# A change to a kernel

A Trainium2 kernel in raw Bass. Each change is traced through the code before it is run; then its result is given, and at the end why.

## The inputs

The reference program's inputs, by name, type and shape:

~~~text
x: float32 [100000, 64]
src: int32 [50000]
dst: int32 [50000]
edge_attr_64: float32 [50000, 64]
L0_gnn_W1: float32 [64, 64]
L0_gnn_b1: float32 [64]
L0_gnn_W2: float32 [64, 64]
L0_gnn_b2: float32 [64]
L1_gnn_deg_hist: int32 [32]
L1_gnn_W_e: float32 [64, 64]
L1_gnn_b_e: float32 [64]
L1_gnn_W_pre: float32 [192, 64]
L1_gnn_b_pre: float32 [64]
L1_gnn_W_post: float32 [832, 64]
L1_gnn_b_post: float32 [64]
L1_gnn_W_lin: float32 [64, 64]
L1_gnn_b_lin: float32 [64]
~~~

## The kernel

This version passes the check below. Parts that the changes do not touch are left out, as marked.

~~~python
import concourse.bass as bass
from concourse import mybir
from contextlib import ExitStack
F32, BF16, I32, U32 = mybir.dt.float32, mybir.dt.bfloat16, mybir.dt.int32, mybir.dt.uint32
ALU = mybir.AluOpType
ACT = mybir.ActivationFunctionType
AX = mybir.AxisListType.X
N, E, D, P = 100000, 50000, 64, 128
TILES = 4
GROUP = TILES * P
GROUPS = -(-E // GROUP)
SLOTS = 4
LAST = divmod(GROUPS - 1, SLOTS)
LAG = 3
EP = GROUPS * GROUP
TAIL = (E - (GROUPS - 1) * GROUP) // TILES
DTAIL = (N - (2 * GROUPS - 1) * GROUP) // TILES
DEFAULT = EP
FAR = 1 << 20
LOW = -3.0e38
EPS = 1e-5
BINS = 32
assert GROUPS % SLOTS == 2 and LAG == SLOTS - 1 and 0 < DTAIL <= P and (E - (GROUPS - 1) * GROUP) % TILES == 0
def need(eng, sem, value):
    if not isinstance(value, int) or value > 0:
        eng.wait_ge(sem, value)
def settle(eng):
    eng.nop(nofuse=True)
class Order:
    def __init__(self, eng, sem, n):
        self.eng, self.sem, self.n = eng, sem, n
    def begin(self, turn):
        self.base, self.k = turn * self.n, 0
    def link(self, ins):
        ins.then_inc(self.sem, 1)
        self.k += 1
        self.eng.wait_ge(self.sem, self.base + self.k)
    def end(self):
        assert self.k == self.n, (self.k, self.n)
def turns(eng, step):
    for g in range(SLOTS + 1):
        step(*divmod(g, SLOTS))
    with eng.Fori(1, LAST[0]) as i:
        for s in range(1, SLOTS):
            step(i, s)
        step(i + 1, 0)
    step(*LAST)
def before(i, s, n=1):
    if s >= n:
        return i, s - n
    if isinstance(i, int) and i == 0:
        return None
    return i - 1, s - n + SLOTS
def uses(s):
    return len(range(s, GROUPS, SLOTS))
def gnn(nc, x, src, dst, edge_attr, W1, b1, W2, b2, deg_hist, W_e, b_e, W_pre, b_pre,
        W_post, b_post, W_lin, b_lin, out):
    with ExitStack() as ctx:
        def sb(name, shape, dt=F32):
            return ctx.enter_context(nc.sbuf_tensor(name, shape, dt))
        def sem(name):
            return ctx.enter_context(nc.semaphore(name))
        def each_slot(name):
            return [sem(f"{name}_{s}") for s in range(SLOTS)]
        slot_of = nc.dram_tensor("slot_of", (N, 1), I32).ap()
        hop1 = nc.dram_tensor("hop1", (EP + 1, D), F32).ap()
        hop2 = nc.dram_tensor("hop2", (EP + 1, D), F32).ap()
        xsrc_d = nc.dram_tensor("xsrc_d", (EP, D), F32).ap()
        slots_d = nc.dram_tensor("slots_d", (EP, 1), I32).ap()
        keep_d = nc.dram_tensor("keep_d", (1, EP), BF16).ap()
        low_d = nc.dram_tensor("low_d", (1, EP), BF16).ap()
        irec_d = nc.dram_tensor("irec_d", (EP, 2), I32).ap()
        gidx_d = nc.dram_tensor("gidx_d", (EP, 1), I32).ap()
        frec_d = nc.dram_tensor("frec_d", (EP, 3), F32).ap()
        R = GROUPS
# ... lines 76 to 78 left out
        keep = sb("keep", [R, GROUP])
# ... lines 80 to 95 left out
        ident = sb("ident", [P, P])
        eps_col = sb("eps_col", [P, 1])
        one_col = sb("one_col", [P, 1])
        sign = sb("sign", [P, 1])
# ... lines 100 to 114 left out
        bias2 = sb("bias2", [P, 1])
        sbias2 = sb("sbias2", [P, 1])
# ... lines 117 to 131 left out
        f_h = sb("f_h", [D + 1, 3 * D])
# ... lines 133 to 141 left out
        ps = ctx.enter_context(nc.psum_tensor("ps", [P, 8, 512], F32))
# ... lines 143 to 157 left out
        L = []
# ... lines 159 to 162 left out
            b["irec"] = [sb(n(f"irec{s}_"), [P, TILES, 2], I32) for s in range(SLOTS)]
            b["slots"] = [sb(n(f"slots{s}_"), [P, TILES], I32) for s in range(SLOTS)]
            b["keep"] = [sb(n(f"kp{s}_"), [D, GROUP], BF16) for s in range(SLOTS)]
            b["x8"] = [sb(n(f"x8{s}_"), [P, 2 * TILES, D]) for s in range(SLOTS)]
# ... lines 167 to 172 left out
            b["S"] = [sb(n(f"S{s}_"), [D + 1, GROUP]) for s in range(2)]
# ... lines 174 to 188 left out
        c["irec"] = [sb(f"irec3{s}", [P, TILES, 2], I32) for s in range(SLOTS)]
        c["frec"] = [sb(f"frec3{s}", [P, TILES, 3]) for s in range(SLOTS)]
        c["keep"] = [sb(f"keep3{s}", [P, GROUP], BF16) for s in range(SLOTS)]
        c["low"] = [sb(f"low3{s}", [P, GROUP], BF16) for s in range(SLOTS)]
        c["x8"] = L[0]["x8"]
        c["y8"] = [sb(f"y83{s}", [P, 2 * TILES, D]) for s in range(SLOTS)]
        c["x2"] = [sb(f"x23{s}", [P, 2 * TILES, D]) for s in range(2)]
        c["xc"] = sb("xc3", [P, 2 * TILES, D])
        c["sq"] = sb("sq3", [P, 2 * TILES, D])
        c["st"] = sb("st3", [P, 4, 2 * TILES])
        c["cat"] = [sb(f"cat3{s}", [P, TILES, 2 * D]) for s in range(2)]
        c["hd"] = [sb(f"hd3{s}", [P, TILES, D]) for s in range(2)]
        c["catT"] = sb("catT3", [P, GROUP])
        c["hdT"] = [sb(f"hdT3{s}", [D + 1, GROUP]) for s in range(2)]
        c["u1"] = sb("u13", [P, GROUP])
        c["u2"] = sb("u23", [P, GROUP])
        c["r1"] = [sb(f"r13{s}", [P, GROUP]) for s in range(2)]
        c["r2"] = [sb(f"r23{s}", [P, GROUP]) for s in range(2)]
        c["ms"] = sb("ms3", [P, TILES, 2 * D])
# ... lines 208 to 212 left out
        c["o1"] = sb("o13", [P, TILES, D])
        c["o"] = [sb(f"o3{s}", [P, TILES, D]) for s in range(SLOTS)]
        pCat, pC, pH, pR, pM = (ps[:, q, :] for q in range(5))
        pF = ps[:, 6:8, :].rearrange("p b (k n) -> p (b k) n", n=256)
        for t in ("idx_loaded", "target_loaded", "inputs_loaded", "ends_gathered",
                  "out_stored"):
            c[t] = each_slot(t + "_3")
        for t in ("summed", "rows_read", "sumsq_ready", "std_ready", "h_ready", "catT_done", "catT_ready", "msg_done", "hdT_done",
# ... lines 221 to 223 left out
        block = ctx.enter_context(nc.Block())
        def grp(ap, i, s, rows=P):
            if isinstance(i, int):
                r0 = (SLOTS * i + s) * GROUP
                return ap[r0:r0 + rows * TILES].rearrange("(p k) f -> p (k f)", k=TILES)
            return ap[bass.ds(i * (SLOTS * GROUP) + s * GROUP, rows * TILES)].rearrange("(p k) f -> p (k f)", k=TILES)
        def last(i, s):
            return isinstance(i, int) and (i, s) == LAST
        def dense_rows(ap, layer, i, s):
            full = not (layer == 2 and last(i, s))
            rows = P if full else DTAIL
            off = (layer - 1) * GROUPS * GROUP
            if isinstance(i, int):
                r0 = off + (SLOTS * i + s) * GROUP
                v = ap[r0:r0 + rows * TILES]
            else:
                v = ap[bass.ds(i * (SLOTS * GROUP) + s * GROUP + off, rows * TILES)]
            return v.rearrange("(p k) f -> p (k f)", k=TILES), rows
        def mask(ap, i, s, parts):
            if isinstance(i, int):
                v = ap[:, (SLOTS * i + s) * GROUP:(SLOTS * i + s + 1) * GROUP]
            else:
                v = ap[:, bass.ds(i * (SLOTS * GROUP) + s * GROUP, GROUP)]
            return v.to_broadcast([parts, GROUP])
# ... lines 248 to 268 left out
        MEAN, MIN, MAX, STD = range(4)
# ... lines 270 to 276 left out
        def _(sp):
# ... lines 278 to 289 left out
            for layer in (1, 2):
                b = L[layer - 1]
                def step(i, s):
                    rows = TAIL if last(i, s) else P
                    if layer == 1:
                        need(sp, b["rows_gathered"][s], 64 * i)
                        need(sp, b["slots_moved"][s], 64 * i)
                        settle(sp)
                        sp.dma_start(b["irec"][s][:, :, :].rearrange("p k f -> p (k f)"),
                                     grp(irec_d, i, s)).then_inc(b["idx_loaded"][s], 16)
                    else:
                        need(sp, b["slots_moved"][s], 64 * i)
                        settle(sp)
                    sp.dma_start(b["isrc"][s][0:rows, :], grp(src2, i, s, rows)).then_inc(b["idx_loaded"][s], 16)
                    need(sp, b["dense_stored"][s], 16 * i)
                    settle(sp)
                    v, r = dense_rows(x, layer, i, s)
                    sp.dma_start(b["x8"][s][0:r, TILES:2 * TILES, :].rearrange("p k f -> p (k f)"),
                                 v).then_inc(b["inputs_loaded"][s], 16)
                    need(sp, b["scanned"], (SLOTS * i + s) - SLOTS + 1)
                    settle(sp)
                    sp.dma_start(b["keep"][s][:, :], mask(keep_d, i, s, D)).then_inc(b["inputs_loaded"][s], 16)
                turns(sp, step)
            for s in range(SLOTS):
                sp.wait_ge(L[0]["rows_saved"][s], 16 * uses(s))
                sp.wait_ge(L[0]["dense_stored"][s], 16 * uses(s))
                sp.wait_ge(L[1]["rows_saved"][s], 16 * uses(s))
                sp.wait_ge(L[1]["hop_stored"][s], 16 * uses(s))
            sp.wait_ge(s_fready, 1)
            sp.dma_start(frec_d.rearrange("(r c) f -> r (c f)", c=GROUP),
                         frec_all[:, :, :].rearrange("r c f -> r (c f)")).then_inc(s_rec, 16)
            sp.wait_ge(s_rec, 80)
            def step3(i, s):
                need(sp, c["ends_gathered"][s], 128 * i)
                settle(sp)
                sp.dma_start(c["gidx"][s][:, :], grp(gidx_d, i, s)).then_inc(c["idx_loaded"][s], 16)
                sp.dma_start(c["slots"][s][:, :], grp(slots_d, i, s)).then_inc(c["idx_loaded"][s], 16)
                need(sp, c["summed"], (SLOTS * i + s) - SLOTS + 1)
                settle(sp)
                flat3 = lambda t: t.rearrange("p k f -> p (k f)")
                sp.dma_start(flat3(c["x8"][s][:, 0:TILES, :]), grp(xsrc_d, i, s)).then_inc(c["inputs_loaded"][s], 16)
                sp.dma_start(flat3(c["y8"][s][:, TILES:2 * TILES, :]), grp(hop2, i, s)).then_inc(c["inputs_loaded"][s], 16)
                need(sp, c["catT_done"], (SLOTS * i + s) - 1)
                settle(sp)
                rows = TAIL if last(i, s) else P
                sp.dma_start(c["cat"][s % 2][0:rows, :, D:2 * D],
                             grp(edge_attr, i, s, rows).rearrange("p (k f) -> p k f", f=D)).then_inc(
                                 c["inputs_loaded"][s], 16)
                need(sp, c["scanned"], 2 * (SLOTS * i + s - SLOTS + 1))
                settle(sp)
                sp.dma_start(c["keep"][s][:, :], mask(keep_d, i, s, P)).then_inc(c["inputs_loaded"][s], 16)
                sp.dma_start(c["low"][s][:, :], mask(low_d, i, s, P)).then_inc(c["inputs_loaded"][s], 16)
                need(sp, c["out_ready"], (SLOTS * i + s) - SLOTS + 1)
                settle(sp)
                sp.dma_start(c["frec"][s][:, :, :].rearrange("p k f -> p (k f)"),
                             grp(frec_d, i, s)).then_inc(c["inputs_loaded"][s], 16)
                need(sp, c["out_stored"][s], 64 * i)
                settle(sp)
                sp.dma_start(c["irec"][s][:, :, :].rearrange("p k f -> p (k f)"),
                             grp(irec_d, i, s)).then_inc(c["target_loaded"][s], 16)
            turns(sp, step3)
            for s in range(SLOTS):
                sp.wait_ge(c["out_stored"][s], 64 * uses(s))
        @block.gpsimd
        def _(pool):
            pool.iota(irec_all[:, :, 1], pattern=[[1, GROUP]], base=0, channel_multiplier=GROUP).then_inc(s_iota, 1)
            pool.memset(ident[:, :], 0.0).then_inc(s_ident0, 1)
            pool.wait_ge(s_ident0, 1)
            pool.affine_select(out=ident[:, :], in_=ident[:, :], compare_op=ALU.not_equal, fill=1.0, base=0,
# ... lines 359 to 361 left out
            def gather(dest, table, index, done):
                pool.indirect_dma_start(dest, None, table, bass.IndirectOffsetOnAxis(ap=index.bitcast(U32), axis=0)
                                        ).then_inc(done, 16)
            def scatter(table, index, source, done):
                pool.indirect_dma_start(table, bass.IndirectOffsetOnAxis(ap=index.bitcast(U32), axis=0), source,
                                        None, bounds_check=N - 1, oob_is_err=False).then_inc(done, 16)
            pool.wait_ge(s_fill, 16)
            b = L[0]
            def step1(i, s):
                pool.wait_ge(b["idx_loaded"][s], 32 * i + 32)
                need(pool, b["rows_saved"][s], 16 * i)
                need(pool, b["rows_read"], (SLOTS * i + s) - SLOTS + 1)
                settle(pool)
                for k in range(TILES):
                    gather(b["x8"][s][:, k, :], x, b["isrc"][s][:, k:k + 1], b["rows_gathered"][s])
                for k in range(TILES):
                    scatter(slot_of, b["irec"][s][:, k, 0:1], b["irec"][s][:, k, 1:2], b["slots_moved"][s])
# ... lines 379 to 384 left out
            def rows2(i, s):
                pool.wait_ge(q["slots_moved"][s], 64 * i + 64)
                need(pool, q["transposed"], (SLOTS * i + s) - SLOTS + 1)
                settle(pool)
                for k in range(TILES):
                    gather(q["x8"][s][:, k, :], hop1, q["slots"][s][:, k:k + 1], q["rows_gathered"][s])
            def step2(i, s):
                pool.wait_ge(q["idx_loaded"][s], 16 * i + 16)
                need(pool, q["rows_gathered"][s], 64 * i)
                need(pool, q["rows_saved"][s], 16 * i)
                settle(pool)
                for k in range(TILES):
                    gather(q["slots"][s][:, k:k + 1], slot_of, q["isrc"][s][:, k:k + 1], q["slots_moved"][s])
                if before(i, s):
                    rows2(*before(i, s))
# ... lines 400 to 405 left out
            def out3(i, s):
                pool.wait_ge(c["out_ready"], SLOTS * i + s + 1)
                pool.wait_ge(c["target_loaded"][s], 16 * i + 16)
                settle(pool)
                for k in range(TILES):
                    scatter(out, c["irec"][s][:, k, 0:1], c["o"][s][:, k, :], c["out_stored"][s])
            def step3(i, s):
                pool.wait_ge(c["idx_loaded"][s], 32 * i + 32)
                need(pool, c["summed"], (SLOTS * i + s) - SLOTS + 1)
                settle(pool)
                for k in range(TILES):
                    gather(c["y8"][s][:, k, :], hop2, c["slots"][s][:, k:k + 1], c["ends_gathered"][s])
                for k in range(TILES):
                    gather(c["x8"][s][:, TILES + k, :], x, c["gidx"][s][:, k:k + 1], c["ends_gathered"][s])
                if before(i, s, LAG):
                    out3(*before(i, s, LAG))
            turns(pool, step3)
            for g in range(GROUPS - LAG, GROUPS):
                out3(*divmod(g, SLOTS))
        @block.tensor
        def _(pe):
            pe.wait_ge(s_ident, 1)
            nw = 16 * (len(loads) + len(wloads))
            pe.wait_ge(s_ld, nw)
            T = nc.tensor.transpose
            M = nc.tensor.matmul
            def mm(o, l, r, start=True, stop=True):
                return M(o, l, r, start=start, stop=stop)
            T(ps[0:D, 0, 0:D], we[:, :], ident[0:D, 0:D])
# ... lines 435 to 467 left out
                def products(i, s):
                    g = SLOTS * i + s
                    pe.wait_ge(b["dT_ready"], g + 1)
                    need(pe, b["dense_ready"], g)
                    for k in range(TILES):
                        ins = mm(b["pO"][:, k * D:(k + 1) * D], b["dT"][s % 2][:, k * P:(k + 1) * P], w_dense[:, :])
                    ins.then_inc(b["dense_product"], 1)
                    pe.wait_ge(b["scanned"], g + 1)
                    need(pe, b["hop_ready"], g)
                    for k in range(TILES):
                        ins = mm(b["pZ"][:, k * D:(k + 1) * D], b["S"][s % 2][:, k:GROUP:TILES], w[:, :])
                    ins.then_inc(b["hop_product"], 1)
                def step(i, s):
                    g = SLOTS * i + s
                    pe.wait_ge(b["h_ready"], g + 1)
                    if layer == 2:
                        pe.wait_ge(b["rows_gathered"][s], 64 * i + 64)
                    need(pe, b["dT_ready"], g)
                    settle(pe)
                    for k in range(TILES):
                        T(b["pD"][0:D, k * P:(k + 1) * P], b["h8"][s % 2][:, TILES + k, :], ident[:, :])
                    rows = b["h8"] if layer == 1 else b["x8"]
                    for k in range(TILES):
                        ins = T(b["pT"][0:D, k:GROUP:TILES], rows[s % len(rows)][:, k, :], ident[:, :])
                    ins.then_inc(b["transposed"], 1)
                    if before(i, s):
                        products(*before(i, s))
# ... lines 495 to 499 left out
            def finals(i, s):
                g = SLOTS * i + s
                pe.wait_ge(c["spread_ready"], g + 1)
                need(pe, c["msT_ready"], g)
                for k in range(TILES):
                    ins = T(pM[:, k * P:(k + 1) * P], c["ms"][:, k, :], ident[:, :])
                ins.then_inc(c["msT_done"], 1)
                pe.wait_ge(c["msT_ready"], g + 1)
                pe.wait_ge(c["hdT_ready"], g + 1)
                need(pe, c["final_read"], g)
                for k in range(TILES):
                    mm(pF[:, k, 0:3 * D], c["r2"][s % 2][:, k:GROUP:TILES], f_xn[:, :], stop=False)
                    mm(pF[:, k, 0:3 * D], c["hdT"][s % 2][:, k * P:(k + 1) * P], f_h[:, :], start=False, stop=False)
                    ins = mm(pF[:, k, 0:3 * D], c["msT"][:, k * P:(k + 1) * P], f_ms[:, :], start=False)
                ins.then_inc(c["final_done"], 1)
            def step3(i, s):
                g = SLOTS * i + s
                pe.wait_ge(c["h_ready"], g + 1)
                pe.wait_ge(c["inputs_loaded"][s], 96 * i + 96)
                need(pe, c["catT_ready"], g)
                for k in range(TILES):
                    ins = T(pCat[:, k:GROUP:TILES], c["cat"][s % 2][:, k, :], ident[:, :])
                ins.then_inc(c["catT_done"], 1)
                need(pe, c["hdT_ready"], g)
                settle(pe)
                for k in range(TILES):
                    ins = T(pH[0:D, k * P:(k + 1) * P], c["hd"][s % 2][:, k, :], ident[:, :])
                ins.then_inc(c["hdT_done"], 1)
                pe.wait_ge(c["catT_ready"], g + 1)
                need(pe, c["msg_ready"], g)
                mm(pC[:, :], wcat[:, :, :].rearrange("p a f -> p (a f)"), c["catT"][:, :]).then_inc(c["msg_done"], 1)
                if before(i, s):
                    finals(*before(i, s))
                pe.wait_ge(c["scanned"], 2 * g + 2)
                need(pe, c["moments_read"], g)
                for k in range(TILES):
                    ins = T(pR[:, k * P:(k + 1) * P], c["r1"][s % 2][:, k:GROUP:TILES], ident[:, :])
                ins.then_inc(c["back_done"], 1)
            turns(pe, step3)
            finals(*LAST)
        @block.scalar
        def _(act):
            A = nc.scalar.activation
# ... lines 543 to 545 left out
            A(logb[:, :], bins[:, :], ACT.Ln).then_inc(s_ac, 1)
            A(two_col[:, 0:1], one_col[:, :], ACT.Ln, bias=one_col[:, :]).then_inc(s_ac, 1)
            A(two_col[:, 1:2], one_col[:, :], ACT.Sqrt, bias=eps_col[:, :], scale=0.0).then_inc(s_ac, 1)
            act.wait_ge(s_dv, 2)
# ... lines 550 to 559 left out
                def stores(i, s):
                    g = SLOTS * i + s
                    act.wait_ge(b["hop_product"], g + 1)
                    need(act, b["hop_stored"][s], 16 * i)
                    A(flat3(b["z"][s][:, :, :]), b["pZ"][:, 0:TILES * D],
                      ACT.Relu if layer == 1 else ACT.Copy).then_inc(b["hop_ready"], 1)
                    act.wait_ge(b["hop_ready"], g + 1)
                    act.dma_start(grp((hop1, hop2)[layer - 1], i, s), flat3(b["z"][s][:, :, :])).then_inc(
                        b["hop_stored"][s], 16)
                    act.wait_ge(b["dense_ready"], g + 1)
                    v, r = dense_rows(out, layer, i, s)
                    act.dma_start(v, flat3(b["o"][s][0:r, :, :])).then_inc(b["dense_stored"][s], 16)
                def step(i, s):
                    g = SLOTS * i + s
                    lo = 0 if layer == 1 else TILES
                    if layer == 1:
                        act.wait_ge(b["rows_gathered"][s], 64 * i + 64)
                        act.dma_start(grp(xsrc_d, i, s), flat3(b["x8"][s][:, 0:TILES, :])).then_inc(
                            b["rows_saved"][s], 16)
                    else:
                        act.wait_ge(b["slots_moved"][s], 64 * i + 64)
                        act.dma_start(grp(slots_d, i, s), b["slots"][s][:, :]).then_inc(b["rows_saved"][s], 16)
                    act.wait_ge(b["sumsq_ready"], g + 1)
                    A(b["st"][:, 2, lo:], b["st"][:, 1, lo:], ACT.Sqrt, bias=eps_col[:, :],
                      scale=1.0 / D).then_inc(b["std_ready"], 1)
                    act.wait_ge(b["transposed"], g + 1)
                    need(act, b["scanned"], g - 1)
                    A(b["hT"][s % 2][:, :], b["pT"][0:D, :], ACT.Copy).then_inc(b["hT_ready"], 1)
                    need(act, b["dense_product"], g - 1)
                    A(b["dT"][s % 2][0:D, :], b["pD"][0:D, :], ACT.Copy).then_inc(b["dT_ready"], 1)
                    if before(i, s):
                        stores(*before(i, s))
                turns(act, step)
                stores(*LAST)
            def spread(i, s):
                g = SLOTS * i + s
                act.wait_ge(c["var_ready"], g + 1)
                A(c["ms"][:, :, D:2 * D], c["var"][:, :, :], ACT.Sqrt).then_inc(c["spread_ready"], 1)
                act.wait_ge(c["msT_done"], g + 1)
                need(act, c["final_done"], g)
                A(c["msT"][:, :], pM[:, :], ACT.Copy).then_inc(c["msT_ready"], 1)
            def step3(i, s):
                g = SLOTS * i + s
                act.wait_ge(c["sumsq_ready"], g + 1)
                A(c["st"][:, 2, :], c["st"][:, 1, :], ACT.Sqrt, bias=eps_col[:, :], scale=1.0 / D).then_inc(
                    c["std_ready"], 1)
                act.wait_ge(c["catT_done"], g + 1)
                need(act, c["msg_done"], g)
                A(c["catT"][:, :], pCat[:, :], ACT.Copy).then_inc(c["catT_ready"], 1)
                act.wait_ge(c["hdT_done"], g + 1)
                need(act, c["final_done"], g - 1)
                A(c["hdT"][s % 2][0:D, :], pH[0:D, :], ACT.Copy).then_inc(c["hdT_ready"], 1)
                act.wait_ge(c["msg_done"], g + 1)
                need(act, c["scanned"], 2 * g)
                A(c["u1"][0:D, :], pC[0:D, :], ACT.Identity, bias=bias2[0:D, :])
                A(c["u1"][D:P, :], pC[D:P, :], ACT.Square, bias=bias2[D:P, :])
                A(c["u2"][:, :], pC[:, :], ACT.Identity, bias=sbias2[:, :], scale=sign[:, :]).then_inc(
                    c["msg_ready"], 1)
                if before(i, s):
                    spread(*before(i, s))
            turns(act, step3)
            spread(*LAST)
        @block.vector
        def _(dve):
            V = nc.vector
# ... lines 625 to 640 left out
                for s in range(2):
                    V.memset(b["dT"][s % 2][D:D + 1, :], 1.0)
                    V.memset(b["S"][s % 2][D:D + 1, :], 1.0)
            for s in range(2):
                V.memset(c["hdT"][s % 2][D:D + 1, :], 1.0)
            chain = Order(dve, s_wready, 0)
            chain.begin(0)
            link = chain.link
# ... lines 649 to 707 left out
            V.tensor_scalar(frec_all[:, :, 1], logd[:, :], avg[0:R, 4:5], None, ALU.mult)
            V.tensor_scalar(frec_all[:, :, 2], rlogd[:, :], avg[0:R, 3:4], None, ALU.mult).then_inc(s_fready, 1)
            def wide(t, n):
                return t.rearrange("p (k o) -> p k o", o=1).to_broadcast([P, n, D])
            def moments(o, b, rows, lo, n, g, read, sumsq, std):
                hi = lo + n
                o.link(V.tensor_reduce(b["st"][:, 0, lo:hi], rows, AX, ALU.add))
                o.link(V.tensor_scalar(b["st"][:, 3, lo:hi], b["st"][:, 0, lo:hi], -1.0 / D, None, ALU.mult))
                ins = V.tensor_tensor(b["xc"][:, lo:hi, :], rows, wide(b["st"][:, 3, lo:hi], n), ALU.add)
                ins.then_inc(read, 1)
                dve.wait_ge(read, g + 1)
                o.link(V.tensor_tensor(b["sq"][:, lo:hi, :], b["xc"][:, lo:hi, :], b["xc"][:, lo:hi, :], ALU.mult))
                V.tensor_reduce(b["st"][:, 1, lo:hi], b["sq"][:, lo:hi, :], AX, ALU.add).then_inc(sumsq, 1)
                dve.wait_ge(std, g + 1)
                o.link(V.reciprocal(b["st"][:, 3, lo:hi], b["st"][:, 2, lo:hi]))
            for layer in (1, 2):
                b = L[layer - 1]
# ... lines 725 to 733 left out
                    V.tensor_tensor_scan(b["S"][s % 2][0:D, :], b["keep"][s][:, :], b["hT"][s % 2][:, :], state,
                                         ALU.mult, ALU.add).then_inc(b["scanned"], 1)
# ... lines 736 to 740 left out
                def step(i, s):
                    g = SLOTS * i + s
                    o.begin(g)
                    dve.wait_ge(b["inputs_loaded"][s], 32 * i + 32)
                    dx = b["x8"][s][:, TILES:2 * TILES, :]
                    bb = b2all[:, :].rearrange("p (o f) -> p o f", o=1).to_broadcast([P, TILES, D])
                    o.link(V.tensor_tensor(dx, dx, bb, ALU.add))
                    if layer == 1:
                        dve.wait_ge(b["rows_gathered"][s], 64 * i + 64)
                    moments(o, b, b["x8"][s][:, lo:lo + n, :], lo, n, g, b["rows_read"], b["sumsq_ready"],
                            b["std_ready"])
                    need(dve, b["transposed"], g - 1)
                    V.scalar_tensor_tensor(b["h8"][s % 2][:, lo:lo + n, :], b["xc"][:, lo:lo + n, :], 0.0,
                                           wide(b["st"][:, 3, lo:lo + n], n), ALU.max, ALU.mult).then_inc(
                                               b["h_ready"], 1)
                    o.end()
                    if before(i, s):
                        results(*before(i, s))
# ... lines 759 to 762 left out
            def spread(i, s):
                g = SLOTS * i + s
                oc.begin(g)
                dve.wait_ge(c["back_done"], g + 1)
                dve.wait_ge(c["inputs_loaded"][s], 96 * i + 96)
                need(dve, c["msT_done"], g)
                ins = V.tensor_tensor(c["ms"][:, :, :], pR[:, :].rearrange("p (k f) -> p k f", f=2 * D),
                                      deg_of(s, 0).to_broadcast([P, TILES, 2 * D]), ALU.mult)
                ins.then_inc(c["moments_read"], 1)
                dve.wait_ge(c["moments_read"], g + 1)
                oc.link(V.tensor_tensor(c["m2"][:, :, :], c["ms"][:, :, 0:D], c["ms"][:, :, 0:D], ALU.mult))
                need(dve, c["spread_ready"], g)
                oc.link(V.tensor_tensor(c["m2"][:, :, :], c["ms"][:, :, D:2 * D], c["m2"][:, :, :], ALU.subtract))
                V.tensor_scalar(c["var"][:, :, :], c["m2"][:, :, :], 0.0, EPS, ALU.max, ALU.add).then_inc(
                    c["var_ready"], 1)
                oc.end()
            def scans(i, s):
                g = SLOTS * i + s
                dve.wait_ge(c["msg_ready"], g + 1)
                dve.wait_ge(c["inputs_loaded"][s], 96 * i + 96)
                need(dve, c["scanned"], 2 * g)
                need(dve, c["back_done"], g - 1)
                need(dve, c["final_done"], g - 1)
                first = before(i, s) is None
                V.tensor_tensor_scan(c["r1"][s % 2][:, :], c["keep"][s][:, :], c["u1"][:, :],
                                     0.0 if first else c["r1"][1 - s % 2][:, GROUP - 1:GROUP],
                                     ALU.mult, ALU.add).then_inc(c["scanned"], 1)
                V.tensor_tensor_scan(c["r2"][s % 2][:, :], c["low"][s][:, :], c["u2"][:, :],
                                     LOW if first else c["r2"][1 - s % 2][:, GROUP - 1:GROUP],
                                     ALU.add, ALU.max).then_inc(c["scanned"], 1)
            def final(i, s):
                g = SLOTS * i + s
                od.begin(g)
                dve.wait_ge(c["final_done"], g + 1)
                need(dve, c["out_stored"][s], 64 * i)
                V.tensor_tensor(c["o1"][:, :, :], pF[:, :, 0:D], c["x2"][s % 2][:, TILES:2 * TILES, :], ALU.add)
                V.tensor_tensor(c["t1"][:, :, :], pF[:, :, D:2 * D], deg_of(s, 1).to_broadcast([P, TILES, D]),
                                ALU.mult)
                ins = V.tensor_tensor(c["t2"][:, :, :], pF[:, :, 2 * D:3 * D],
                                      deg_of(s, 2).to_broadcast([P, TILES, D]), ALU.mult)
                ins.then_inc(c["final_read"], 1)
                dve.wait_ge(c["final_read"], g + 1)
                od.link(V.tensor_tensor(c["t1"][:, :, :], c["t1"][:, :, :], c["t2"][:, :, :], ALU.add))
                V.tensor_tensor(c["o"][s][:, :, :], c["o1"][:, :, :], c["t1"][:, :, :], ALU.add).then_inc(
                    c["out_ready"], 1)
                od.end()
            def step3(i, s):
                g = SLOTS * i + s
                oa.begin(g)
                dve.wait_ge(c["inputs_loaded"][s], 96 * i + 96)
                dve.wait_ge(c["ends_gathered"][s], 128 * i + 128)
                need(dve, c["out_ready"], g - 1)
                V.tensor_tensor(c["x2"][s % 2][:, :, :], c["x8"][s][:, :, :], c["y8"][s][:, :, :], ALU.add).then_inc(
                    c["summed"], 1)
                dve.wait_ge(c["summed"], g + 1)
                moments(oa, c, c["x2"][s % 2][:, :, :], 0, 2 * TILES, g, c["rows_read"], c["sumsq_ready"],
                        c["std_ready"])
                need(dve, c["hdT_done"], g - 1)
                V.scalar_tensor_tensor(c["cat"][s % 2][:, :, 0:D], c["xc"][:, 0:TILES, :], 0.0,
                                       wide(c["st"][:, 3, 0:TILES], TILES), ALU.max, ALU.mult)
                V.scalar_tensor_tensor(c["hd"][s % 2][:, :, :], c["xc"][:, TILES:, :], 0.0,
                                       wide(c["st"][:, 3, TILES:], TILES), ALU.max, ALU.mult).then_inc(c["h_ready"], 1)
                oa.end()
                if before(i, s):
                    spread(*before(i, s))
                scans(i, s)
                if before(i, s):
                    final(*before(i, s))
            turns(dve, step3)
            spread(*LAST)
            final(*LAST)
_INS = ['x', 'src', 'dst', 'edge_attr_64', 'L0_gnn_W1', 'L0_gnn_b1', 'L0_gnn_W2', 'L0_gnn_b2', 'L1_gnn_deg_hist',
        'L1_gnn_W_e', 'L1_gnn_b_e', 'L1_gnn_W_pre', 'L1_gnn_b_pre', 'L1_gnn_W_post', 'L1_gnn_b_post',
        'L1_gnn_W_lin', 'L1_gnn_b_lin']
def kernel(**inputs):
# ... lines 838 to 843 left out
    for name in _INS:
        a = _np.ascontiguousarray(inputs[name])
        arrays[f"in_{name}_dram"] = a
        args.append(nc.dram_tensor(f"in_{name}_dram", a.shape, _mybir.dt.from_np(a.dtype), kind="ExternalInput").ap())
    args.append(nc.dram_tensor("out_0_dram", (N, D), _mybir.dt.float32, kind="ExternalOutput").ap())
# ... lines 849 to 852 left out
~~~

## The check

Each version is built for the chip and then run in the instruction-level simulator with its race detector on. The run must end, and the outputs must be finite and agree with the reference within bounds. A version can fail by a data race, a semaphore race, a deadlock, NaN or inf, wrong values, a read of memory that it has not written, or a refusal by the build. The simulator fills memory that was never written with NaN and refuses most reads of bytes that still belong to an earlier tile.

## Change 1, to the kernel above

~~~diff
--- before.py
+++ after.py
@@ -11,7 +11,7 @@
 GROUPS = -(-E // GROUP)
 SLOTS = 4
 LAST = divmod(GROUPS - 1, SLOTS)
-LAG = 3
+SCAN, SPREAD, FINISH, SCATTER = 1, 2, 3, 5
 EP = GROUPS * GROUP
 TAIL = (E - (GROUPS - 1) * GROUP) // TILES
 DTAIL = (N - (2 * GROUPS - 1) * GROUP) // TILES
@@ -20,7 +20,7 @@
 LOW = -3.0e38
 EPS = 1e-5
 BINS = 32
-assert GROUPS % SLOTS == 2 and LAG == SLOTS - 1 and 0 < DTAIL <= P and (E - (GROUPS - 1) * GROUP) % TILES == 0
+assert GROUPS % SLOTS == 2 and 0 < DTAIL <= P and (E - (GROUPS - 1) * GROUP) % TILES == 0
 def need(eng, sem, value):
     if not isinstance(value, int) or value > 0:
         eng.wait_ge(sem, value)
@@ -37,20 +37,23 @@
         self.eng.wait_ge(self.sem, self.base + self.k)
     def end(self):
         assert self.k == self.n, (self.k, self.n)
-def turns(eng, step):
-    for g in range(SLOTS + 1):
+def turns(eng, step, first=SLOTS + 1):
+    for g in range(first):
         step(*divmod(g, SLOTS))
-    with eng.Fori(1, LAST[0]) as i:
-        for s in range(1, SLOTS):
-            step(i, s)
-        step(i + 1, 0)
-    step(*LAST)
+    start, at = divmod(first, SLOTS)
+    with eng.Fori(start, LAST[0] - (at > LAST[1] + 1)) as i:
+        for s in range(at, at + SLOTS):
+            step(i + s // SLOTS if s >= SLOTS else i, s % SLOTS)
+    for g in range(GROUPS - (GROUPS - first) % SLOTS, GROUPS):
+        step(*divmod(g, SLOTS))
 def before(i, s, n=1):
-    if s >= n:
-        return i, s - n
-    if isinstance(i, int) and i == 0:
+    back = -((s - n) // SLOTS)
+    if isinstance(i, int) and i < back:
         return None
-    return i - 1, s - n + SLOTS
+    return (i - back if back else i), (s - n) % SLOTS
+def after_last(stage, lag):
+    for g in range(GROUPS - lag, GROUPS):
+        stage(*divmod(g, SLOTS))
 def uses(s):
     return len(range(s, GROUPS, SLOTS))
 def gnn(nc, x, src, dst, edge_attr, W1, b1, W2, b2, deg_hist, W_e, b_e, W_pre, b_pre,
@@ -191,17 +194,17 @@
         c["keep"] = [sb(f"keep3{s}", [P, GROUP], BF16) for s in range(SLOTS)]
         c["low"] = [sb(f"low3{s}", [P, GROUP], BF16) for s in range(SLOTS)]
         c["x8"] = L[0]["x8"]
-        c["y8"] = [sb(f"y83{s}", [P, 2 * TILES, D]) for s in range(SLOTS)]
-        c["x2"] = [sb(f"x23{s}", [P, 2 * TILES, D]) for s in range(2)]
+        c["y8"] = L[1]["x8"]
+        c["x2"] = [sb(f"x23{s}", [P, 2 * TILES, D]) for s in range(SLOTS)]
         c["xc"] = sb("xc3", [P, 2 * TILES, D])
         c["sq"] = sb("sq3", [P, 2 * TILES, D])
         c["st"] = sb("st3", [P, 4, 2 * TILES])
         c["cat"] = [sb(f"cat3{s}", [P, TILES, 2 * D]) for s in range(2)]
         c["hd"] = [sb(f"hd3{s}", [P, TILES, D]) for s in range(2)]
         c["catT"] = sb("catT3", [P, GROUP])
-        c["hdT"] = [sb(f"hdT3{s}", [D + 1, GROUP]) for s in range(2)]
-        c["u1"] = sb("u13", [P, GROUP])
-        c["u2"] = sb("u23", [P, GROUP])
+        c["hdT"] = L[0]["S"] + L[1]["S"]
+        c["u1"] = [sb(f"u13{s}", [P, GROUP]) for s in range(2)]
+        c["u2"] = [sb(f"u23{s}", [P, GROUP]) for s in range(2)]
         c["r1"] = [sb(f"r13{s}", [P, GROUP]) for s in range(2)]
         c["r2"] = [sb(f"r23{s}", [P, GROUP]) for s in range(2)]
         c["ms"] = sb("ms3", [P, TILES, 2 * D])
@@ -214,7 +217,7 @@
         c["o"] = [sb(f"o3{s}", [P, TILES, D]) for s in range(SLOTS)]
         pCat, pC, pH, pR, pM = (ps[:, q, :] for q in range(5))
         pF = ps[:, 6:8, :].rearrange("p b (k n) -> p (b k) n", n=256)
-        for t in ("idx_loaded", "target_loaded", "inputs_loaded", "ends_gathered",
+        for t in ("idx_loaded", "target_loaded", "degrees_loaded", "inputs_loaded", "ends_gathered",
                   "out_stored"):
             c[t] = each_slot(t + "_3")
         for t in ("summed", "rows_read", "sumsq_ready", "std_ready", "h_ready", "catT_done", "catT_ready", "msg_done", "hdT_done",
@@ -319,6 +322,16 @@
             sp.dma_start(frec_d.rearrange("(r c) f -> r (c f)", c=GROUP),
                          frec_all[:, :, :].rearrange("r c f -> r (c f)")).then_inc(s_rec, 16)
             sp.wait_ge(s_rec, 80)
+            def degrees(i, s):
+                need(sp, c["out_ready"], (SLOTS * i + s) - SLOTS + 1)
+                settle(sp)
+                sp.dma_start(c["frec"][s][:, :, :].rearrange("p k f -> p (k f)"),
+                             grp(frec_d, i, s)).then_inc(c["degrees_loaded"][s], 16)
+            def targets(i, s):
+                need(sp, c["out_stored"][s], 64 * i)
+                settle(sp)
+                sp.dma_start(c["irec"][s][:, :, :].rearrange("p k f -> p (k f)"),
+                             grp(irec_d, i, s)).then_inc(c["target_loaded"][s], 16)
             def step3(i, s):
                 need(sp, c["ends_gathered"][s], 128 * i)
                 settle(sp)
@@ -339,15 +352,13 @@
                 settle(sp)
                 sp.dma_start(c["keep"][s][:, :], mask(keep_d, i, s, P)).then_inc(c["inputs_loaded"][s], 16)
                 sp.dma_start(c["low"][s][:, :], mask(low_d, i, s, P)).then_inc(c["inputs_loaded"][s], 16)
-                need(sp, c["out_ready"], (SLOTS * i + s) - SLOTS + 1)
-                settle(sp)
-                sp.dma_start(c["frec"][s][:, :, :].rearrange("p k f -> p (k f)"),
-                             grp(frec_d, i, s)).then_inc(c["inputs_loaded"][s], 16)
-                need(sp, c["out_stored"][s], 64 * i)
-                settle(sp)
-                sp.dma_start(c["irec"][s][:, :, :].rearrange("p k f -> p (k f)"),
-                             grp(irec_d, i, s)).then_inc(c["target_loaded"][s], 16)
-            turns(sp, step3)
+                if before(i, s, SCAN):
+                    degrees(*before(i, s, SCAN))
+                if before(i, s, FINISH):
+                    targets(*before(i, s, FINISH))
+            turns(sp, step3, 9)
+            after_last(degrees, SCAN)
+            after_last(targets, FINISH)
             for s in range(SLOTS):
                 sp.wait_ge(c["out_stored"][s], 64 * uses(s))
         @block.gpsimd
@@ -417,11 +428,10 @@
                     gather(c["y8"][s][:, k, :], hop2, c["slots"][s][:, k:k + 1], c["ends_gathered"][s])
                 for k in range(TILES):
                     gather(c["x8"][s][:, TILES + k, :], x, c["gidx"][s][:, k:k + 1], c["ends_gathered"][s])
-                if before(i, s, LAG):
-                    out3(*before(i, s, LAG))
-            turns(pool, step3)
-            for g in range(GROUPS - LAG, GROUPS):
-                out3(*divmod(g, SLOTS))
+                if before(i, s, SCATTER):
+                    out3(*before(i, s, SCATTER))
+            turns(pool, step3, 9)
+            after_last(out3, SCATTER)
         @block.tensor
         def _(pe):
             pe.wait_ge(s_ident, 1)
@@ -509,13 +519,22 @@
                 need(pe, c["final_read"], g)
                 for k in range(TILES):
                     mm(pF[:, k, 0:3 * D], c["r2"][s % 2][:, k:GROUP:TILES], f_xn[:, :], stop=False)
-                    mm(pF[:, k, 0:3 * D], c["hdT"][s % 2][:, k * P:(k + 1) * P], f_h[:, :], start=False, stop=False)
+                    mm(pF[:, k, 0:3 * D], c["hdT"][s][:, k * P:(k + 1) * P], f_h[:, :], start=False, stop=False)
                     ins = mm(pF[:, k, 0:3 * D], c["msT"][:, k * P:(k + 1) * P], f_ms[:, :], start=False)
                 ins.then_inc(c["final_done"], 1)
+            def back(i, s):
+                g = SLOTS * i + s
+                pe.wait_ge(c["scanned"], 2 * g + 2)
+                need(pe, c["moments_read"], g)
+                for k in range(TILES):
+                    ins = T(pR[:, k * P:(k + 1) * P], c["r1"][s % 2][:, k:GROUP:TILES], ident[:, :])
+                ins.then_inc(c["back_done"], 1)
             def step3(i, s):
                 g = SLOTS * i + s
+                if before(i, s, SCAN):
+                    back(*before(i, s, SCAN))
                 pe.wait_ge(c["h_ready"], g + 1)
-                pe.wait_ge(c["inputs_loaded"][s], 96 * i + 96)
+                pe.wait_ge(c["inputs_loaded"][s], 80 * i + 80)
                 need(pe, c["catT_ready"], g)
                 for k in range(TILES):
                     ins = T(pCat[:, k:GROUP:TILES], c["cat"][s % 2][:, k, :], ident[:, :])
@@ -528,15 +547,11 @@
                 pe.wait_ge(c["catT_ready"], g + 1)
                 need(pe, c["msg_ready"], g)
                 mm(pC[:, :], wcat[:, :, :].rearrange("p a f -> p (a f)"), c["catT"][:, :]).then_inc(c["msg_done"], 1)
-                if before(i, s):
-                    finals(*before(i, s))
-                pe.wait_ge(c["scanned"], 2 * g + 2)
-                need(pe, c["moments_read"], g)
-                for k in range(TILES):
-                    ins = T(pR[:, k * P:(k + 1) * P], c["r1"][s % 2][:, k:GROUP:TILES], ident[:, :])
-                ins.then_inc(c["back_done"], 1)
-            turns(pe, step3)
-            finals(*LAST)
+                if before(i, s, SPREAD):
+                    finals(*before(i, s, SPREAD))
+            turns(pe, step3, 9)
+            after_last(back, SCAN)
+            after_last(finals, SPREAD)
         @block.scalar
         def _(act):
             A = nc.scalar.activation
@@ -607,18 +622,18 @@
                 need(act, c["msg_done"], g)
                 A(c["catT"][:, :], pCat[:, :], ACT.Copy).then_inc(c["catT_ready"], 1)
                 act.wait_ge(c["hdT_done"], g + 1)
-                need(act, c["final_done"], g - 1)
-                A(c["hdT"][s % 2][0:D, :], pH[0:D, :], ACT.Copy).then_inc(c["hdT_ready"], 1)
+                need(act, c["final_done"], g - SLOTS + 1)
+                A(c["hdT"][s][0:D, :], pH[0:D, :], ACT.Copy).then_inc(c["hdT_ready"], 1)
                 act.wait_ge(c["msg_done"], g + 1)
-                need(act, c["scanned"], 2 * g)
-                A(c["u1"][0:D, :], pC[0:D, :], ACT.Identity, bias=bias2[0:D, :])
-                A(c["u1"][D:P, :], pC[D:P, :], ACT.Square, bias=bias2[D:P, :])
-                A(c["u2"][:, :], pC[:, :], ACT.Identity, bias=sbias2[:, :], scale=sign[:, :]).then_inc(
+                need(act, c["scanned"], 2 * g - 2)
+                A(c["u1"][s % 2][0:D, :], pC[0:D, :], ACT.Identity, bias=bias2[0:D, :])
+                A(c["u1"][s % 2][D:P, :], pC[D:P, :], ACT.Square, bias=bias2[D:P, :])
+                A(c["u2"][s % 2][:, :], pC[:, :], ACT.Identity, bias=sbias2[:, :], scale=sign[:, :]).then_inc(
                     c["msg_ready"], 1)
-                if before(i, s):
-                    spread(*before(i, s))
-            turns(act, step3)
-            spread(*LAST)
+                if before(i, s, SPREAD):
+                    spread(*before(i, s, SPREAD))
+            turns(act, step3, 9)
+            after_last(spread, SPREAD)
         @block.vector
         def _(dve):
             V = nc.vector
@@ -641,8 +656,6 @@
                 for s in range(2):
                     V.memset(b["dT"][s % 2][D:D + 1, :], 1.0)
                     V.memset(b["S"][s % 2][D:D + 1, :], 1.0)
-            for s in range(2):
-                V.memset(c["hdT"][s % 2][D:D + 1, :], 1.0)
             chain = Order(dve, s_wready, 0)
             chain.begin(0)
             link = chain.link
@@ -709,7 +722,7 @@
             V.tensor_scalar(frec_all[:, :, 2], rlogd[:, :], avg[0:R, 3:4], None, ALU.mult).then_inc(s_fready, 1)
             def wide(t, n):
                 return t.rearrange("p (k o) -> p k o", o=1).to_broadcast([P, n, D])
-            def moments(o, b, rows, lo, n, g, read, sumsq, std):
+            def moments(o, b, rows, lo, n, g, read, sumsq, std, meanwhile=None):
                 hi = lo + n
                 o.link(V.tensor_reduce(b["st"][:, 0, lo:hi], rows, AX, ALU.add))
                 o.link(V.tensor_scalar(b["st"][:, 3, lo:hi], b["st"][:, 0, lo:hi], -1.0 / D, None, ALU.mult))
@@ -718,6 +731,8 @@
                 dve.wait_ge(read, g + 1)
                 o.link(V.tensor_tensor(b["sq"][:, lo:hi, :], b["xc"][:, lo:hi, :], b["xc"][:, lo:hi, :], ALU.mult))
                 V.tensor_reduce(b["st"][:, 1, lo:hi], b["sq"][:, lo:hi, :], AX, ALU.add).then_inc(sumsq, 1)
+                if meanwhile:
+                    meanwhile()
                 dve.wait_ge(std, g + 1)
                 o.link(V.reciprocal(b["st"][:, 3, lo:hi], b["st"][:, 2, lo:hi]))
             for layer in (1, 2):
@@ -764,7 +779,7 @@
                 g = SLOTS * i + s
                 oc.begin(g)
                 dve.wait_ge(c["back_done"], g + 1)
-                dve.wait_ge(c["inputs_loaded"][s], 96 * i + 96)
+                dve.wait_ge(c["degrees_loaded"][s], 16 * i + 16)
                 need(dve, c["msT_done"], g)
                 ins = V.tensor_tensor(c["ms"][:, :, :], pR[:, :].rearrange("p (k f) -> p k f", f=2 * D),
                                       deg_of(s, 0).to_broadcast([P, TILES, 2 * D]), ALU.mult)
@@ -779,15 +794,15 @@
             def scans(i, s):
                 g = SLOTS * i + s
                 dve.wait_ge(c["msg_ready"], g + 1)
-                dve.wait_ge(c["inputs_loaded"][s], 96 * i + 96)
+                dve.wait_ge(c["inputs_loaded"][s], 80 * i + 80)
                 need(dve, c["scanned"], 2 * g)
                 need(dve, c["back_done"], g - 1)
                 need(dve, c["final_done"], g - 1)
                 first = before(i, s) is None
-                V.tensor_tensor_scan(c["r1"][s % 2][:, :], c["keep"][s][:, :], c["u1"][:, :],
+                V.tensor_tensor_scan(c["r1"][s % 2][:, :], c["keep"][s][:, :], c["u1"][s % 2][:, :],
                                      0.0 if first else c["r1"][1 - s % 2][:, GROUP - 1:GROUP],
                                      ALU.mult, ALU.add).then_inc(c["scanned"], 1)
-                V.tensor_tensor_scan(c["r2"][s % 2][:, :], c["low"][s][:, :], c["u2"][:, :],
+                V.tensor_tensor_scan(c["r2"][s % 2][:, :], c["low"][s][:, :], c["u2"][s % 2][:, :],
                                      LOW if first else c["r2"][1 - s % 2][:, GROUP - 1:GROUP],
                                      ALU.add, ALU.max).then_inc(c["scanned"], 1)
             def final(i, s):
@@ -795,7 +810,7 @@
                 od.begin(g)
                 dve.wait_ge(c["final_done"], g + 1)
                 need(dve, c["out_stored"][s], 64 * i)
-                V.tensor_tensor(c["o1"][:, :, :], pF[:, :, 0:D], c["x2"][s % 2][:, TILES:2 * TILES, :], ALU.add)
+                V.tensor_tensor(c["o1"][:, :, :], pF[:, :, 0:D], c["x2"][s][:, TILES:2 * TILES, :], ALU.add)
                 V.tensor_tensor(c["t1"][:, :, :], pF[:, :, D:2 * D], deg_of(s, 1).to_broadcast([P, TILES, D]),
                                 ALU.mult)
                 ins = V.tensor_tensor(c["t2"][:, :, :], pF[:, :, 2 * D:3 * D],
@@ -809,28 +824,31 @@
             def step3(i, s):
                 g = SLOTS * i + s
                 oa.begin(g)
-                dve.wait_ge(c["inputs_loaded"][s], 96 * i + 96)
+                dve.wait_ge(c["inputs_loaded"][s], 80 * i + 80)
                 dve.wait_ge(c["ends_gathered"][s], 128 * i + 128)
-                need(dve, c["out_ready"], g - 1)
-                V.tensor_tensor(c["x2"][s % 2][:, :, :], c["x8"][s][:, :, :], c["y8"][s][:, :, :], ALU.add).then_inc(
+                need(dve, c["out_ready"], g - SLOTS + 1)
+                V.tensor_tensor(c["x2"][s][:, :, :], c["x8"][s][:, :, :], c["y8"][s][:, :, :], ALU.add).then_inc(
                     c["summed"], 1)
                 dve.wait_ge(c["summed"], g + 1)
-                moments(oa, c, c["x2"][s % 2][:, :, :], 0, 2 * TILES, g, c["rows_read"], c["sumsq_ready"],
-                        c["std_ready"])
+                moments(oa, c, c["x2"][s][:, :, :], 0, 2 * TILES, g, c["rows_read"], c["sumsq_ready"],
+                        c["std_ready"],
+                        lambda: scans(*before(i, s, SCAN)) if before(i, s, SCAN) else None)
                 need(dve, c["hdT_done"], g - 1)
                 V.scalar_tensor_tensor(c["cat"][s % 2][:, :, 0:D], c["xc"][:, 0:TILES, :], 0.0,
                                        wide(c["st"][:, 3, 0:TILES], TILES), ALU.max, ALU.mult)
                 V.scalar_tensor_tensor(c["hd"][s % 2][:, :, :], c["xc"][:, TILES:, :], 0.0,
                                        wide(c["st"][:, 3, TILES:], TILES), ALU.max, ALU.mult).then_inc(c["h_ready"], 1)
                 oa.end()
-                if before(i, s):
-                    spread(*before(i, s))
-                scans(i, s)
-                if before(i, s):
-                    final(*before(i, s))
-            turns(dve, step3)
+                if before(i, s, SPREAD):
+                    spread(*before(i, s, SPREAD))
+                if before(i, s, FINISH):
+                    final(*before(i, s, FINISH))
+            turns(dve, step3, 9)
+            after_last(scans, SCAN)
+            spread(*divmod(GROUPS - 2, SLOTS))
+            final(*divmod(GROUPS - 3, SLOTS))
             spread(*LAST)
-            final(*LAST)
+            after_last(final, FINISH - 1)
 _INS = ['x', 'src', 'dst', 'edge_attr_64', 'L0_gnn_W1', 'L0_gnn_b1', 'L0_gnn_W2', 'L0_gnn_b2', 'L1_gnn_deg_hist',
         'L1_gnn_W_e', 'L1_gnn_b_e', 'L1_gnn_W_pre', 'L1_gnn_b_pre', 'L1_gnn_W_post', 'L1_gnn_b_post',
         'L1_gnn_W_lin', 'L1_gnn_b_lin']
~~~

### Trace

1. Hunks in order.
- `LAG` becomes `SCAN, SPREAD, FINISH, SCATTER = 1, 2, 3, 5`. `turns` gains `first`, `before` is rewritten, and `after_last` is new.
- `y8` becomes `L[1]["x8"]`. `x2` goes to four slots. `hdT` becomes `L[0]["S"] + L[1]["S"]`. `u1` and `u2` go to two slots.
- New semaphores `degrees_loaded`.
- SP: the frec and irec loads move to `degrees` (lag 1) and `targets` (lag 3).
- Pool: `out3` at lag 5.
- PE: `back` at lag 1, `finals` at lag 2, `inputs_loaded` counted in 80s.
- ACT: `spread` at lag 2, with new thresholds for `hdT` and `u1`/`u2`.
- DVE: the hdT memset is removed. `scans` runs inside `moments`, `spread` at lag 2, `final` at lag 3, followed by a written-out tail.

2. Loop coverage. GROUPS = 98 and LAST = (24, 1).
- first = 5: start, at = 1, 1. `Fori(1, 24)` covers g = 5..96. The tail starts at 98 - 93 % 4 = 97.
- first = 9: start 2, at 1. The loop covers g = 9..96 and the tail is 97.
- `before(1, 0, 5)`: back = 2, so None, correct for g = 4. `before(1, 1, 5)` gives (0, 0). In the loop `before(i+1, 0, 5)` gives (i-1, 3), so g = 12 maps to 7.

Every group is stepped once and each lag maps correctly.

3. Do the counts of `inputs_loaded` agree? The loads are x8, y8, cat, keep and low: 5 × 16 = 80. `degrees_loaded` gets 16 per use and its next load waits for `out_ready` at g-3, after `final` of the previous user. `target_loaded` is guarded by `out_stored`. No later increment can fill an earlier wait. The counts close.

4. Deadlock, middle trip g = 20.
- DVE `scans(19)` needs `msg_ready` 20 (ACT step 19), `back_done` 18 (PE step 18) and `final_done` 18 (`finals(17)`, PE step 19).
- PE step 20 opens with `back(19)`, needing `scanned` 40 (inside DVE step 20) and `moments_read` 19 (`spread(18)`, later in DVE step 20).
- DVE reaches `spread(18)` through `std_ready` 21 (ACT, needing only sumsq) and `hdT_done` 19 (PE step 18). It then needs `back_done` 19, `msT_done` 18 and `spread_ready` 18, all from steps 19.
- `final(17)` needs `final_done` 18 from PE step 19. Nothing in DVE step 20 needs the rest of PE step 20.
- Pool step 20 runs `out3(15)`, which needs `final(15)` (DVE step 18) and `targets(15)` (SP step 18).

The cycle does not close.

5. Tail. DVE does `scans(97)`, `spread(96)`, `final(95)`, `spread(97)`, `final(96)`, `final(97)`. PE does `back(97)`, which needs `moments_read` 97 from `spread(96)`, then `finals(96)` and `finals(97)`. `spread(97)` needs `msT_done` 97 from `finals(96)`. `finals(96)` needs `final_read` 96 from `final(95)`, already issued. `finals(97)` needs `final_read` 97 from `final(96)`. It terminates, and the `Order` turns stay ascending.

6. Buffers inside phase 3.
- `x2[s]` is rewritten after `out_ready` g-3, i.e. after `final(g-4)`.
- `hdT[s]` is rewritten after `final_done` g-3, i.e. after `finals(g-4)`.
- `u1[s % 2]` is rewritten after `scanned` 2g-2, both scans of g-2.
- `r1` waits for `back_done` g-1 and `r2` for `final_done` g-1.
- `pR` is rewritten after `moments_read`, `pM` after `msT_ready`, `pF` after `final_read`.
- `ms` waits for `msT_done`; `st` and `xc` are rewritten on DVE behind its wait for `summed`, and the std wait covers ACT's read of `st`.

All are held by a count.

7. Who writes row D of `hdT`? The kept `V.memset(b["S"][s % 2][D:D + 1, :], 1.0)` does; layer scans write only `0:D`. The shape [65, 512] matches. The last S readers are `products`, and ACT passes `hop_product` for LAST before phase 3. This closes. Growth in SBUF: y8 -8192, x2 +4096, hdT -4096, u1/u2 +4096 bytes, so -4096 net.

8. `y8` over `L[1]["x8"]`: are the layer 2 users finished? Half `[0:TILES]` is read by PE transposes, which precede `hT_ready`, the scan and `hop_product`, hence `hop_stored`. That half closes.

9. Half `[TILES:2 * TILES]` is `dx`, updated in place with the bias and reduced by `moments`. Is it read later? Layer code guards its reload with `need(sp, b["dense_stored"][s], 16 * i)`. Only something at the dense output explains waiting that late: `results` apparently adds `dx` to `pO`. That body is partly left out.

Before phase 3, SP waits for `L[0]["dense_stored"]`, both `rows_saved`, and `L[1]["hop_stored"]`. None of these waits is for `L[1]["dense_stored"]`. That was harmless when `y8` was its own buffer.

10. Does `hop_stored` imply the dense result? For g = 96, slot 0, yes: ACT passes `dense_ready` 97 in `stores(96)` before `stores(97)`. For g = 97, slot 1, the chain is `scanned` 98, `hop_product`, `hop_ready`, DMA, `hop_stored`. ACT waits `dense_ready` 98 only after issuing that DMA. PE needs `dense_ready` only to 97. So nothing printed orders the dense result of g = 97 before `hop_stored[1]`, unless it sits before the scan on DVE. Five hidden lines follow the scan in `results`, room for the `dense_product` wait and the addition, while the nine before it must hold the set-up and `state`.

11. Does another wait close it? `s_fready` is incremented before the layer loop in DVE's program. `s_rec` 80 only adds the frec store. In SP's step3 for g = 1, `summed`, at -2, is skipped; the y8 load into slot 1 `[TILES:2 * TILES]` follows. SP's `dense_stored` waits in layer 2 reach only 16*24 for slot 1, the use before last. A possible Pool wait in the left-out lines would not hold SP's load. The Trainium skill's page "DMA: Bandwidth & Descriptors" makes the completion semaphore the ordering a kernel author has; none is waited on here.

So the load may write `L[1]["x8"][1]` with no order after DVE's dense read of g = 97. In time the DVE read probably finishes first, so values would likely survive, but the order is missing.

12. Weighing. Loop coverage, counts, tails and phase 3 buffers all close. One fault stands: the aliased `y8` is written by SP in slot 1 without a wait for layer 2's last dense result. It rests on the inferred residual read and its place after the scan, both suggested by the guard and line layout. The forecast is a data race on that buffer; if the hidden read comes before the scan, the version passes.

Verdict before the run: it fails with a data race (chance of passing: 40 in 100).

### Result

The version failed with a data race.

~~~text
RaceCondition: Single-core race (core 0)
WRITE(x81_2) without proper synchronization with prior op READ(x81_2) which is DVE instruction #2039, but this WRITE is only synchronized with DVE instructions through #2038. The current op is SDMA packets on HWDGE queue of SP (qSPDynamicHW) engines 0,1,2,3,4,5,6,7,8,9,10,11,12,13,14,15 (#751 on engine 0).
Prior Instruction I-4916 : DVE TensorTensor wait:S[dense_stored_l2_1]>=384 out=[dt.float32@o1_2_set:[[256, 128], [1, 256]]] in=[dt.float32@ps_set+3584:[[4096, 128], [1, 256]], dt.float32@x81_2_set+256:[[512, 128], [1, 256]]] op=AluOpType.add  update:S[dense_ready_l2]++1
Current Instruction I-471 :  SP DMACopy out=[dt.float32@x81_2_set+256:[[512, 128], [1, 256]]] in=[dt.float32@hop2_set+32768:[[256, 128], [1, 256]]] queue=qSPDynamicHW mode=Copy oob_is_err=True cce_op=AluOpType.bypass single_packet=False ant_dge_precooked=True  update:S[inputs_loaded_3_1]+=16
~~~

## Trying a fix

Step 9 found it: the READ `x81_2` is DVE #2039, which adds `ps` to `x8[1]` and raises `dense_ready_l2`; I-471, SP's `y8` load, is ordered only through #2038. SP lacks a wait on `L[1]["dense_stored"][s]`, whose last DMA follows `dense_ready` 98.

~~~diff
--- before.py
+++ after.py
@@ -318,4 +318,5 @@
                 sp.wait_ge(L[0]["dense_stored"][s], 16 * uses(s))
                 sp.wait_ge(L[1]["rows_saved"][s], 16 * uses(s))
+                sp.wait_ge(L[1]["dense_stored"][s], 16 * uses(s))
                 sp.wait_ge(L[1]["hop_stored"][s], 16 * uses(s))
             sp.wait_ge(s_fready, 1)
~~~

For slot 1 the new wait asks for 16 * 25 = 400, reached only after ACT has waited for `dense_ready` 98 and its store has ended. Layer 2 stores need nothing from SP's phase 3, so no cycle arises, and no buffer grows. Pool's `y8` gathers follow SP through `idx_loaded`. The `S` tiles under `hdT` are covered by `hop_product`. What remains is a later fault in phase 3 that the first race hid; the counts recheck clean. Chance of passing: 87 in 100.

The patched version failed with a data race.

~~~text
RaceCondition: Single-core race (core 0)
WRITE(o13) without proper synchronization with prior op READ(o13) which is DVE instruction #3994, but this WRITE is only synchronized with DVE instructions through #3993.
Prior Instruction I-5685 : DVE TensorTensor wait:S[order_d_3]>=97 out=[dt.float32@o30_set:[[256, 128], [1, 256]]] in=[dt.float32@o13_set:[[256, 128], [1, 256]], dt.float32@t13_set:[[256, 128], [1, 256]]] op=AluOpType.add  update:S[out_ready_3]++1
Current Instruction I-5688 : DVE TensorTensor wait:S[out_stored_3_1]>=1536 out=[dt.float32@o13_set:[[256, 128], [1, 256]]] in=[dt.float32@ps_set+3072:[[4096, 128], [256, 4], [1, 64]], dt.float32@x231_set+256:[[512, 128], [1, 256]]] op=AluOpType.add 
~~~

### A second try, on top of the first

The first fault is gone; another that it hid shows. I-5685 is the last add of `final(96)`: it waits `order_d_3` 97 and reads `o13`. I-5688 opens `final(97)`, as `out_stored_3_1` >= 1536 is 64 * 24, and rewrites `o13`. Between them DVE waits only for `final_done` 98 and that store count. `finals(97)` needs `final_read` 97, raised before I-5685. In the loop, step g+1 waits for `out_ready` g-2, which counts step g's `final(g-3)`. In the change's tail, `final(95)` and `final(96)` are separated by `spread(LAST)`, whose own waits cover it, but `after_last(final, FINISH - 1)` puts nothing between 96 and 97. `t1` has the same gap. A repair must make DVE wait for `out_ready` g before `o1` and `t1` are rewritten; inside `final` this covers every call.

~~~diff
--- before.py
+++ after.py
@@ -811,4 +811,5 @@
                 od.begin(g)
                 dve.wait_ge(c["final_done"], g + 1)
+                need(dve, c["out_ready"], g)
                 need(dve, c["out_stored"][s], 64 * i)
                 V.tensor_tensor(c["o1"][:, :, :], pF[:, :, 0:D], c["x2"][s][:, TILES:2 * TILES, :], ALU.add)
~~~

Before `final(g)` exactly g increments of `out_ready` have been issued, all by earlier DVE adds, so the wait ends without another engine and cannot close a cycle. For g = 97 it asks for 97, raised by I-5685, which orders both `o1` and `t1`. No space or count changes. The other tail neighbours hold: `m2` and `var` follow `moments_read` and the links. The fault lay in the last `final`, so little is left for another to hide in. Chance of passing: 92 in 100.

The patched version passed the check.

The first patch removed the `x81_2` race and the second passed, so both waits together cure the faults; the patched version was not run on a chip. The `out_ready` wait adds real order only before `final(97)`: earlier calls already had it. "A repair must make DVE wait for `out_ready` g" is too strong: two slots each for `o1` and `t1`, chosen by `s % 2`, would also keep `final(97)` off the buffers that `final(96)` reads. No part of the change is given up.

## Why change 1 failed

The rule comes from the messages and the code: a write needs a wait or an explicit drain that covers an engine's earlier read, even on the same engine. Before the change, `y8` had its own buffers `y83{s}`, and `spread(*LAST)` stood between the last two `final` calls; its waits covered the reads of `o1` and `t1`.

On a chip the first order is missing too. However, the hop store and the frec store both complete before the load, and the Trainium skill's page "DMA: Bandwidth & Descriptors" gives about 2 µs fixed cost each, so the read likely finishes first. Harm is unclear (not run).

The trace in hindsight. Steps 9 to 11 decided the first fault. They inferred the left-out `pO` plus `dx` add and its place after the scan from guards and line layout. The message confirms the read and its missing order. It also bears out the place: `hop_stored` orders the load after the last scan, so that scan is at most DVE #2038, and the read is #2039.

Step 12 is false in "phase 3 buffers all close" and in "One fault stands": step 6 never checked `o1` or `t1`, and step 5 tested the tail for termination and ascending turns, not for buffers.

To carry over. When a later phase takes over an earlier phase's buffer, list every last reader of each half and check that a wait before the first new write covers it; a store of a different result need not cover it, as `hop_stored` did not cover the dense read of g = 97. When a tail is written out by hand, check every single buffer again between neighbouring calls, because the waits that separated them in the loop may be gone.
